# First version of a hand-synchronised embedding, three-layer CIN and top-MLP kernel over five engine streams

A Trainium2 kernel in raw Bass, reviewed for correctness before it was run.

## The reference

~~~python
import numpy as np
import jax
import jax.numpy as jnp
def _softmax(x, axis=-1):
    return jax.nn.softmax(x, axis=axis)
def _gelu(x):
    return jax.nn.gelu(x, approximate=True)
def _silu(x):
    return jax.nn.silu(x)
def _sigmoid(x):
    return jax.nn.sigmoid(x)
def _layernorm(x, axis=-1, eps=1e-05):
    m = jnp.mean(x, axis=axis, keepdims=True)
    v = jnp.var(x, axis=axis, keepdims=True)
    return (x - m) / jnp.sqrt(v + eps)
def _scatter_add(tgt, idx, src, axis=0):
    return tgt.at[idx].add(src)
def _segment_sum(src, seg, n):
    return jax.ops.segment_sum(src, seg, n)
kernel_name = 'mk_dlrm_tower_d1_rec_r8_9563c3'
def setup_inputs(seed: int=0):
    np.random.seed(seed)
    _w = jnp.asarray
    def _rec_inputs():
        import jax
        import jax.numpy as jnp
        _tk = jax.random.key(seed)
        dense_ctx = jax.random.normal(jax.random.fold_in(_tk, 190), (2048, 16), jnp.float32)
        ids = jnp.stack([jax.random.randint(jax.random.fold_in(_tk, 200 + f), (2048,), 0, v, jnp.int32) for f, v in enumerate([125000, 125000, 1250, 12500, 12500, 12500, 1000, 125000, 12500, 125000, 1250, 1250, 125000, 1250, 12500, 125000, 1000, 125000, 1250, 125000, 125000, 1000, 1250, 12500, 12500, 1250, 12500, 1250, 1250, 1000, 1250, 125000, 1250, 12500, 1250, 1000, 1250, 1250, 125000])], axis=1)
        tbl_0 = 0.05 * jax.random.normal(jax.random.fold_in(_tk, 500 + 0), (125000, 16), jnp.float32)
        tbl_1 = 0.05 * jax.random.normal(jax.random.fold_in(_tk, 500 + 1), (125000, 16), jnp.float32)
        tbl_2 = 0.05 * jax.random.normal(jax.random.fold_in(_tk, 500 + 2), (1250, 16), jnp.float32)
        tbl_3 = 0.05 * jax.random.normal(jax.random.fold_in(_tk, 500 + 3), (12500, 16), jnp.float32)
        tbl_4 = 0.05 * jax.random.normal(jax.random.fold_in(_tk, 500 + 4), (12500, 16), jnp.float32)
        tbl_5 = 0.05 * jax.random.normal(jax.random.fold_in(_tk, 500 + 5), (12500, 16), jnp.float32)
        tbl_6 = 0.05 * jax.random.normal(jax.random.fold_in(_tk, 500 + 6), (1000, 16), jnp.float32)
        tbl_7 = 0.05 * jax.random.normal(jax.random.fold_in(_tk, 500 + 7), (125000, 16), jnp.float32)
        tbl_8 = 0.05 * jax.random.normal(jax.random.fold_in(_tk, 500 + 8), (12500, 16), jnp.float32)
        tbl_9 = 0.05 * jax.random.normal(jax.random.fold_in(_tk, 500 + 9), (125000, 16), jnp.float32)
        tbl_10 = 0.05 * jax.random.normal(jax.random.fold_in(_tk, 500 + 10), (1250, 16), jnp.float32)
        tbl_11 = 0.05 * jax.random.normal(jax.random.fold_in(_tk, 500 + 11), (1250, 16), jnp.float32)
        tbl_12 = 0.05 * jax.random.normal(jax.random.fold_in(_tk, 500 + 12), (125000, 16), jnp.float32)
        tbl_13 = 0.05 * jax.random.normal(jax.random.fold_in(_tk, 500 + 13), (1250, 16), jnp.float32)
        tbl_14 = 0.05 * jax.random.normal(jax.random.fold_in(_tk, 500 + 14), (12500, 16), jnp.float32)
        tbl_15 = 0.05 * jax.random.normal(jax.random.fold_in(_tk, 500 + 15), (125000, 16), jnp.float32)
        tbl_16 = 0.05 * jax.random.normal(jax.random.fold_in(_tk, 500 + 16), (1000, 16), jnp.float32)
        tbl_17 = 0.05 * jax.random.normal(jax.random.fold_in(_tk, 500 + 17), (125000, 16), jnp.float32)
        tbl_18 = 0.05 * jax.random.normal(jax.random.fold_in(_tk, 500 + 18), (1250, 16), jnp.float32)
        tbl_19 = 0.05 * jax.random.normal(jax.random.fold_in(_tk, 500 + 19), (125000, 16), jnp.float32)
        tbl_20 = 0.05 * jax.random.normal(jax.random.fold_in(_tk, 500 + 20), (125000, 16), jnp.float32)
        tbl_21 = 0.05 * jax.random.normal(jax.random.fold_in(_tk, 500 + 21), (1000, 16), jnp.float32)
        tbl_22 = 0.05 * jax.random.normal(jax.random.fold_in(_tk, 500 + 22), (1250, 16), jnp.float32)
        tbl_23 = 0.05 * jax.random.normal(jax.random.fold_in(_tk, 500 + 23), (12500, 16), jnp.float32)
        tbl_24 = 0.05 * jax.random.normal(jax.random.fold_in(_tk, 500 + 24), (12500, 16), jnp.float32)
        tbl_25 = 0.05 * jax.random.normal(jax.random.fold_in(_tk, 500 + 25), (1250, 16), jnp.float32)
        tbl_26 = 0.05 * jax.random.normal(jax.random.fold_in(_tk, 500 + 26), (12500, 16), jnp.float32)
        tbl_27 = 0.05 * jax.random.normal(jax.random.fold_in(_tk, 500 + 27), (1250, 16), jnp.float32)
        tbl_28 = 0.05 * jax.random.normal(jax.random.fold_in(_tk, 500 + 28), (1250, 16), jnp.float32)
        tbl_29 = 0.05 * jax.random.normal(jax.random.fold_in(_tk, 500 + 29), (1000, 16), jnp.float32)
        tbl_30 = 0.05 * jax.random.normal(jax.random.fold_in(_tk, 500 + 30), (1250, 16), jnp.float32)
        tbl_31 = 0.05 * jax.random.normal(jax.random.fold_in(_tk, 500 + 31), (125000, 16), jnp.float32)
        tbl_32 = 0.05 * jax.random.normal(jax.random.fold_in(_tk, 500 + 32), (1250, 16), jnp.float32)
        tbl_33 = 0.05 * jax.random.normal(jax.random.fold_in(_tk, 500 + 33), (12500, 16), jnp.float32)
        tbl_34 = 0.05 * jax.random.normal(jax.random.fold_in(_tk, 500 + 34), (1250, 16), jnp.float32)
        tbl_35 = 0.05 * jax.random.normal(jax.random.fold_in(_tk, 500 + 35), (1000, 16), jnp.float32)
        tbl_36 = 0.05 * jax.random.normal(jax.random.fold_in(_tk, 500 + 36), (1250, 16), jnp.float32)
        tbl_37 = 0.05 * jax.random.normal(jax.random.fold_in(_tk, 500 + 37), (1250, 16), jnp.float32)
        tbl_38 = 0.05 * jax.random.normal(jax.random.fold_in(_tk, 500 + 38), (125000, 16), jnp.float32)
        _rk = jax.random.fold_in(_tk, 7)
        W_top1 = 0.0606339 * jax.random.normal(jax.random.fold_in(_tk, 801), (272, 512), jnp.float32)
        W_top2 = 0.0441942 * jax.random.normal(jax.random.fold_in(_tk, 802), (512, 256), jnp.float32)
        W_top3 = 0.0625 * jax.random.normal(jax.random.fold_in(_tk, 803), (256, 1), jnp.float32)
        b_top1 = jnp.zeros((512,), jnp.float32)
        b_top2 = jnp.zeros((256,), jnp.float32)
        return (dense_ctx, ids, tbl_0, tbl_1, tbl_2, tbl_3, tbl_4, tbl_5, tbl_6, tbl_7, tbl_8, tbl_9, tbl_10, tbl_11, tbl_12, tbl_13, tbl_14, tbl_15, tbl_16, tbl_17, tbl_18, tbl_19, tbl_20, tbl_21, tbl_22, tbl_23, tbl_24, tbl_25, tbl_26, tbl_27, tbl_28, tbl_29, tbl_30, tbl_31, tbl_32, tbl_33, tbl_34, tbl_35, tbl_36, tbl_37, tbl_38, W_top1, b_top1, W_top2, b_top2, W_top3)
    dense_ctx, ids, tbl_0, tbl_1, tbl_2, tbl_3, tbl_4, tbl_5, tbl_6, tbl_7, tbl_8, tbl_9, tbl_10, tbl_11, tbl_12, tbl_13, tbl_14, tbl_15, tbl_16, tbl_17, tbl_18, tbl_19, tbl_20, tbl_21, tbl_22, tbl_23, tbl_24, tbl_25, tbl_26, tbl_27, tbl_28, tbl_29, tbl_30, tbl_31, tbl_32, tbl_33, tbl_34, tbl_35, tbl_36, tbl_37, tbl_38, W_top1, b_top1, W_top2, b_top2, W_top3 = _rec_inputs()
    def _L0_rec_setup():
        import jax, jax.numpy as jnp
        import numpy as np
        B, F0, D = (256, 39, 16)
        LAYER_SIZES = [128, 128, 128]
        key = jax.random.key(seed)
        ks = jax.random.split(key, 1 + 2 * len(LAYER_SIZES))
        inputs = jax.random.normal(ks[0], (B, F0, D), dtype=jnp.float32)
        out = {'inputs': inputs}
        field_nums = [F0]
        for i, size in enumerate(LAYER_SIZES):
            fk = field_nums[-1]
            fan_in = F0 * fk
            scale = np.sqrt(2.0 / (fan_in + size)).astype(np.float32)
            out[f'w{i}'] = jax.random.normal(ks[1 + 2 * i], (F0, fk, size), dtype=jnp.float32) * scale
            out[f'b{i}'] = jnp.zeros((size,), dtype=jnp.float32)
            field_nums.append(size // 2)
        return out
    _L0_rec_all = _L0_rec_setup()
    _L0_rec_in = {k: v for k, v in _L0_rec_all.items() if k in ('w0', 'w1', 'w2', 'b0', 'b1', 'b2')}
    del _L0_rec_all
    return {'dense_ctx': dense_ctx, 'ids': ids, 'tbl_0': tbl_0, 'tbl_1': tbl_1, 'tbl_2': tbl_2, 'tbl_3': tbl_3, 'tbl_4': tbl_4, 'tbl_5': tbl_5, 'tbl_6': tbl_6, 'tbl_7': tbl_7, 'tbl_8': tbl_8, 'tbl_9': tbl_9, 'tbl_10': tbl_10, 'tbl_11': tbl_11, 'tbl_12': tbl_12, 'tbl_13': tbl_13, 'tbl_14': tbl_14, 'tbl_15': tbl_15, 'tbl_16': tbl_16, 'tbl_17': tbl_17, 'tbl_18': tbl_18, 'tbl_19': tbl_19, 'tbl_20': tbl_20, 'tbl_21': tbl_21, 'tbl_22': tbl_22, 'tbl_23': tbl_23, 'tbl_24': tbl_24, 'tbl_25': tbl_25, 'tbl_26': tbl_26, 'tbl_27': tbl_27, 'tbl_28': tbl_28, 'tbl_29': tbl_29, 'tbl_30': tbl_30, 'tbl_31': tbl_31, 'tbl_32': tbl_32, 'tbl_33': tbl_33, 'tbl_34': tbl_34, 'tbl_35': tbl_35, 'tbl_36': tbl_36, 'tbl_37': tbl_37, 'tbl_38': tbl_38, 'W_top1': W_top1, 'b_top1': b_top1, 'W_top2': W_top2, 'b_top2': b_top2, 'W_top3': W_top3, 'L0_rec_w0': _L0_rec_in['w0'], 'L0_rec_w1': _L0_rec_in['w1'], 'L0_rec_w2': _L0_rec_in['w2'], 'L0_rec_b0': _L0_rec_in['b0'], 'L0_rec_b1': _L0_rec_in['b1'], 'L0_rec_b2': _L0_rec_in['b2']}
def reference(dense_ctx, ids, tbl_0, tbl_1, tbl_2, tbl_3, tbl_4, tbl_5, tbl_6, tbl_7, tbl_8, tbl_9, tbl_10, tbl_11, tbl_12, tbl_13, tbl_14, tbl_15, tbl_16, tbl_17, tbl_18, tbl_19, tbl_20, tbl_21, tbl_22, tbl_23, tbl_24, tbl_25, tbl_26, tbl_27, tbl_28, tbl_29, tbl_30, tbl_31, tbl_32, tbl_33, tbl_34, tbl_35, tbl_36, tbl_37, tbl_38, W_top1, b_top1, W_top2, b_top2, W_top3, L0_rec_w0, L0_rec_w1, L0_rec_w2, L0_rec_b0, L0_rec_b1, L0_rec_b2):
    import jax
    import jax.numpy as jnp
    def _L0_rec_ref(inputs, w0, w1, w2, b0, b1, b2):
        import jax, jax.numpy as jnp
        import numpy as np
        B, F0, D = (256, 39, 16)
        LAYER_SIZES = [128, 128, 128]
        x0 = inputs
        xk = inputs
        params = [(w0, b0), (w1, b1), (w2, b2)]
        n_layers = len(params)
        direct = []
        for idx, (W, b) in enumerate(params):
            z = jnp.einsum('bhd,bkd,hks->bsd', x0, xk, W) + b[None, :, None]
            z = jax.nn.relu(z)
            if idx != n_layers - 1:
                half = z.shape[1] // 2
                xk = z[:, :half, :]
                direct.append(z[:, half:, :])
            else:
                direct.append(z)
        logit = jnp.sum(jnp.concatenate(direct, axis=1), axis=-1)
        return logit
    e = jnp.stack([tbl_0[ids[:, 0]], tbl_1[ids[:, 1]], tbl_2[ids[:, 2]], tbl_3[ids[:, 3]], tbl_4[ids[:, 4]], tbl_5[ids[:, 5]], tbl_6[ids[:, 6]], tbl_7[ids[:, 7]], tbl_8[ids[:, 8]], tbl_9[ids[:, 9]], tbl_10[ids[:, 10]], tbl_11[ids[:, 11]], tbl_12[ids[:, 12]], tbl_13[ids[:, 13]], tbl_14[ids[:, 14]], tbl_15[ids[:, 15]], tbl_16[ids[:, 16]], tbl_17[ids[:, 17]], tbl_18[ids[:, 18]], tbl_19[ids[:, 19]], tbl_20[ids[:, 20]], tbl_21[ids[:, 21]], tbl_22[ids[:, 22]], tbl_23[ids[:, 23]], tbl_24[ids[:, 24]], tbl_25[ids[:, 25]], tbl_26[ids[:, 26]], tbl_27[ids[:, 27]], tbl_28[ids[:, 28]], tbl_29[ids[:, 29]], tbl_30[ids[:, 30]], tbl_31[ids[:, 31]], tbl_32[ids[:, 32]], tbl_33[ids[:, 33]], tbl_34[ids[:, 34]], tbl_35[ids[:, 35]], tbl_36[ids[:, 36]], tbl_37[ids[:, 37]], tbl_38[ids[:, 38]]], axis=1)
    z = _L0_rec_ref(e, L0_rec_w0, L0_rec_w1, L0_rec_w2, L0_rec_b0, L0_rec_b1, L0_rec_b2)
    z = z.reshape(z.shape[0], -1)
    h = jnp.concatenate([z, dense_ctx], axis=1)
    h = jnp.maximum(h @ W_top1 + b_top1, 0.0)
    h = jnp.maximum(h @ W_top2 + b_top2, 0.0)
    y = h @ W_top3
    return y
_drawn_inputs = setup_inputs
def setup_inputs(seed=0):
    import zlib
    import numpy as np
    out = dict(_drawn_inputs(seed))
    spreads = {'b_top1': (0.0, 2.0),
     'b_top2': (0.0, 2.0),
     'L0_rec_b0': (0.0, 0.343),
     'L0_rec_b1': (0.0, 0.538),
     'L0_rec_b2': (0.0, 0.8)}
    factors = {'tbl_0': 8.0,
     'tbl_1': 8.0,
     'tbl_2': 8.0,
     'tbl_3': 8.0,
     'tbl_4': 8.0,
     'tbl_5': 8.0,
     'tbl_6': 8.0,
     'tbl_7': 8.0,
     'tbl_8': 8.0,
     'tbl_9': 8.0,
     'tbl_10': 8.0,
     'tbl_11': 8.0,
     'tbl_12': 8.0,
     'tbl_13': 8.0,
     'tbl_14': 8.0,
     'tbl_15': 8.0,
     'tbl_16': 8.0,
     'tbl_17': 8.0,
     'tbl_18': 8.0,
     'tbl_19': 8.0,
     'tbl_20': 8.0,
     'tbl_21': 8.0,
     'tbl_22': 8.0,
     'tbl_23': 8.0,
     'tbl_24': 8.0,
     'tbl_25': 8.0,
     'tbl_26': 8.0,
     'tbl_27': 8.0,
     'tbl_28': 8.0,
     'tbl_29': 8.0,
     'tbl_30': 8.0,
     'tbl_31': 8.0,
     'tbl_32': 8.0,
     'tbl_33': 8.0,
     'tbl_34': 8.0,
     'tbl_35': 8.0,
     'tbl_36': 8.0,
     'tbl_37': 8.0,
     'tbl_38': 8.0,
     'L0_rec_w0': 8.0,
     'L0_rec_w1': 6.27,
     'L0_rec_w2': 4.759,
     'dense_ctx': 8.0}
    for name, (base, spread) in spreads.items():
        noise = np.random.default_rng([zlib.crc32(name.encode()), seed]).standard_normal(out[name].shape)
        drawn = base * np.exp(spread * noise) if base else spread * noise
        out[name] = jnp.asarray(drawn.astype(out[name].dtype))
    for name, factor in factors.items():
        out[name] = (out[name] * factor).astype(out[name].dtype)
    return out
~~~

## The kernel

A first version; none has passed the check yet.

The kernel gathers 39 embeddings per sample, runs three compressed-interaction layers in 512-column chunks, and feeds the pooled features and the dense context to a three-layer MLP. Layer 0 uses the symmetry of the pair products: 20 cyclic shifts replace 39 by 39 pairs, with each weight added to its transposed partner. VectorE writes products into a four-slot ring that TensorE contracts, while ScalarE applies bias and ReLU. SP prefetches the next chunk's operands from a doubled DRAM copy of x0, and explicit semaphores with loop-dependent thresholds order everything.

~~~python
from contextlib import ExitStack
import concourse.bass as bass
from concourse import mybir
F32 = mybir.dt.float32
I32 = mybir.dt.int32
ALU = mybir.AluOpType
ACT = mybir.ActivationFunctionType
AX_X = mybir.AxisListType.X
P = 128
FIELDS = 39
D = 16
S = 128
HALF = S // 2
CH = 512
DC = CH // P
CPB = D // DC
GT = 4
RING = 4
SHIFTS = FIELDS // 2 + 1
JT = 3
T0 = -(-SHIFTS // JT)
ROWS0 = JT * FIELDS
LAST0 = (SHIFTS - JT * (T0 - 1)) * FIELDS
TK = -(-FIELDS // 2)
GK = TK // GT
FRONT = 2
BACK = GK - FRONT
G0 = [range(0, GT), range(GT, T0)]
PER = 2 * GK + len(G0)
TWICE = 2 * FIELDS
def build(nc, dense, ids, tables, w0, w1, w2, b0, b1, b2, wt1, bt1, wt2, bt2, wt3, eye, out):
    B = ids.shape[0]
    BLOCKS = B // P
    N = B * D
    BLOCK_N = P * D
    CHUNKS = BLOCKS * CPB
    H1 = wt1.shape[1]
    H2 = wt2.shape[1]
    M1, M2 = H1 // P, H2 // P
    assert w0.shape == (FIELDS, FIELDS, S) and GK * GT == TK and CPB == 4 and B % CH == 0
    ctx = ExitStack()
    with ctx:
        def sb(name, shape, dt=F32):
            return ctx.enter_context(nc.sbuf_tensor(name, shape, dt))
        def bank(name):
            return ctx.enter_context(nc.psum_tensor(name, [P, CH], F32))
        def sem(name):
            return ctx.enter_context(nc.semaphore(name))
        x0_rows = nc.dram_tensor("x0_rows", (TWICE, N), F32, kind="Internal")
        w0_sb = sb("w0_sb", [P, T0, S])
        w1_sb = sb("w1_sb", [P, TK, S])
        w2_sb = sb("w2_sb", [P, TK, S])
        bias_sb = sb("bias_sb", [P, 3])
        eye_sb = sb("eye_sb", [P, P])
        ids_sb = sb("ids_sb", [P, BLOCKS, FIELDS], I32)
        ids_cur = sb("ids_cur", [P, FIELDS], I32)
        emb = sb("emb", [P, FIELDS, D])
        x0_t = sb("x0_t", [FIELDS, BLOCK_N])
        pair0 = sb("pair0", [ROWS0, T0 + 1, CH])
        xh_front = sb("xh_front", [P, 2, FRONT * GT, CH])
        xh_back = sb("xh_back", [P, BACK * GT, CH])
        prod = sb("prod", [P, RING, GT, CH])
        direct01 = sb("direct01", [P, 2, CH])
        direct2 = sb("direct2", [P, 2, CH])
        part01 = sb("part01", [P, 2, P])
        part2 = sb("part2", [P, 2, P])
        sum01 = sb("sum01", [P, BLOCKS, P])
        sum2 = sb("sum2", [P, BLOCKS + 1, P])
        dense_sb = sb("dense_sb", [P, BLOCKS, dense.shape[1]])
        bt1_sb = sb("bt1_sb", [P, M1])
        bt2_sb = sb("bt2_sb", [P, M2])
        wt3_sb = sb("wt3_sb", [P, M2, 1])
        w0_swapped = prod[0:ROWS0, RING - 1, :, :].rearrange("p g n -> p (g n)")[:, 0:T0 * S] \
            .rearrange("p (t s) -> p t s", t=T0)
        wt1_sb = xh_front[:, 0, 0:2, :]
        wt1d_sb = xh_front[0:D, 0, 2, :]
        wt2_sb = xh_front[:, 0, 3:5, :].rearrange("p a n -> p (a n)").rearrange("p (k m) -> p k m", k=M1)
        dense_t = xh_back[0:D, 0:B // CH, :]
        h1 = xh_back[:, 4:4 + M1, :]
        h2 = xh_back[:, 8:8 + M2, :]
        y_sb = x0_t[0:1, 0:B]
        z = [bank(f"z{layer}") for layer in range(3)]
        xk = [None, bank("xk1"), bank("xk2")]
        turn = [bank("turn0"), bank("turn1")]
        s_ids = sem("ids_loaded")
        s_eye = sem("eye_loaded")
        s_w0 = sem("w0_loaded")
        s_w = sem("w12_loaded")
        s_small = sem("small_loaded")
        s_zeroed = sem("zeroed")
        s_w0sum = sem("w0_summed")
        s_idcur = sem("ids_copied")
        s_gather = sem("gathered")
        s_turn = sem("turned")
        s_turned = sem("turn_evacuated")
        s_x0 = sem("x0_stored")
        s_pair0 = sem("pair0_loaded")
        s_front = [sem("xh_front_loaded0"), sem("xh_front_loaded1")]
        s_back = [sem(f"xh_back_loaded{g}") for g in range(BACK)]
        s_prod = sem("products_made")
        s_free = sem("ring_slots_freed")
        s_act = [sem(f"layer{layer}_activated") for layer in range(3)]
        s_red01 = sem("direct01_reduced")
        s_red2 = sem("direct2_reduced")
        s_sum01 = sem("sum01_ready")
        s_sum2 = sem("sum2_ready")
        s_top = sem("top_weights_loaded")
        s_dt = sem("dense_turned")
        s_dte = sem("dense_t_ready")
        s_h1 = sem("h1_products")
        s_h1a = sem("h1_ready")
        s_h2 = sem("h2_products")
        s_h2a = sem("h2_ready")
        s_y = sem("y_products")
        s_ya = sem("y_ready")
        s_out = sem("out_stored")
        block = ctx.enter_context(nc.Block())
        LEAD = len(G0)
        PER_BLOCK = PER * CPB
        def start_of(t, c):
            return t * PER_BLOCK + (LEAD + c * PER)
        @block.sync
        def _(sp):
            sp.dma_start(ids_sb[:], ids.rearrange("(t p) f -> p t f", p=P)).then_inc(s_ids, 16)
            sp.dma_start(eye_sb[:], eye).then_inc(s_eye, 16)
            sp.wait_ge(s_zeroed, 1)
            for j in range(SHIFTS):
                t, p0 = j // JT, (j % JT) * FIELDS
                for wrap, lo, hi in ((0, 0, FIELDS - j), (1, FIELDS - j, FIELDS)):
                    if lo == hi:
                        continue
                    k0 = lo + j - wrap * FIELDS
                    step = [[(FIELDS + 1) * S, hi - lo], [1, S]]
                    sp.dma_start(w0_sb[p0 + lo:p0 + hi, t, :],
                                 bass.AP(w0.tensor, (lo * FIELDS + k0) * S, step)).then_inc(s_w0, 16)
                    if j:
                        sp.dma_start(w0_swapped[p0 + lo:p0 + hi, t, :],
                                     bass.AP(w0.tensor, (k0 * FIELDS + lo) * S, step)).then_inc(s_w0, 16)
            def store_x0(t):
                sp.wait_ge(s_turned, t * CPB + CPB)
                for copy in range(2):
                    rows = slice(copy * FIELDS, (copy + 1) * FIELDS)
                    sp.dma_start(x0_rows[rows, bass.ds(t * BLOCK_N, BLOCK_N)], x0_t[:]).then_inc(s_x0, 16)
            def load_pair0(n0):
                for jj in range(JT):
                    rows = slice(jj * FIELDS, (jj + 1) * FIELDS)
                    tiles = T0 if jj * FIELDS < LAST0 else T0 - 1
                    sp.dma_start(pair0[rows, 0:tiles, :],
                                 bass.AP(x0_rows, n0 + jj * N, [[N, FIELDS], [JT * N, tiles], [1, CH]])
                                 ).then_inc(s_pair0, 16)
                    sp.dma_start(pair0[rows, T0, :],
                                 bass.AP(x0_rows, n0, [[N, FIELDS], [1, CH]])).then_inc(s_pair0, 16)
            def load_xh(dst, tile, n0, done):
                for odd in range(2):
                    tiles = min(dst.shape[1], (FIELDS - odd + 1) // 2 - tile)
                    sp.dma_start(dst[odd * HALF:(odd + 1) * HALF, 0:tiles, :],
                                 bass.AP(x0_rows, n0 + (2 * tile + odd) * N, [[0, HALF], [2 * N, tiles], [1, CH]])
                                 ).then_inc(done, 16)
            def load_back(g, n0):
                load_xh(xh_back[:, g * GT:(g + 1) * GT, :], (FRONT + g) * GT, n0, s_back[g])
            store_x0(0)
            sp.wait_ge(s_x0, 32)
            load_pair0(0)
            load_xh(xh_front[:, 0], 0, 0, s_front[0])
            for g in range(BACK):
                load_back(g, 0)
            sp.dma_start(w1_sb[:, 0:TK - 1, :], w1.rearrange("h k s -> (h k) s")[0:(TK - 1) * P, :]
                         .rearrange("(t p) s -> p t s", p=P)).then_inc(s_w, 16)
            sp.dma_start(w1_sb[0:HALF, TK - 1, :], w1[FIELDS - 1]).then_inc(s_w, 16)
            sp.dma_start(w2_sb[:, 0:TK - 1, :], w2.rearrange("h k s -> (h k) s")[0:(TK - 1) * P, :]
                         .rearrange("(t p) s -> p t s", p=P)).then_inc(s_w, 16)
            sp.dma_start(w2_sb[0:HALF, TK - 1, :], w2[FIELDS - 1]).then_inc(s_w, 16)
            def step(t, c):
                at = start_of(t, c)
                n0 = t * BLOCK_N + (c + 1) * CH
                if c == 2:
                    store_x0(t + 1)
                if c == CPB - 1:
                    sp.wait_ge(s_x0, t * 32 + 64)
                sp.wait_ge(s_prod, at)
                load_pair0(n0)
                load_xh(xh_front[:, (c + 1) % 2], 0, n0, s_front[(c + 1) % 2])
                for g in range(BACK):
                    sp.wait_ge(s_prod, at + GK + LEAD + FRONT + g + 1)
                    load_back(g, n0)
            with sp.Fori(0, BLOCKS - 1) as t:
                for c in range(CPB):
                    step(t, c)
            for c in range(CPB - 1):
                at = start_of(BLOCKS - 1, c)
                n0 = (BLOCKS - 1) * BLOCK_N + (c + 1) * CH
                sp.wait_ge(s_prod, at)
                load_pair0(n0)
                load_xh(xh_front[:, (c + 1) % 2], 0, n0, s_front[(c + 1) % 2])
                for g in range(BACK):
                    sp.wait_ge(s_prod, at + GK + LEAD + FRONT + g + 1)
                    load_back(g, n0)
            sp.dma_start(wt1_sb, wt1[0:2 * P, :].rearrange("(k p) m -> p k m", p=P)).then_inc(s_top, 16)
            sp.dma_start(wt1d_sb, wt1[2 * P:2 * P + D, :]).then_inc(s_top, 16)
            sp.dma_start(wt2_sb, wt2.rearrange("(k p) m -> p k m", p=P)).then_inc(s_top, 16)
            sp.wait_ge(s_ya, B // CH)
            sp.dma_start(out.rearrange("b o -> o b"), y_sb).then_inc(s_out, 16)
            sp.wait_ge(s_out, 16)
        @block.gpsimd
        def _(pool):
            def gather(t):
                pool.tensor_copy(ids_cur[:], ids_sb[:, bass.ds(t, 1), :]).then_inc(s_idcur, 1)
                pool.wait_ge(s_idcur, t + 1)
                for f in range(FIELDS):
                    pool.indirect_dma_start(emb[:, f, :], None, tables[f],
                                            bass.IndirectOffsetOnAxis(ap=ids_cur[:, f:f + 1], axis=0)
                                            ).then_inc(s_gather, 16)
            pool.wait_ge(s_ids, 16)
            gather(0)
            with pool.Fori(1, BLOCKS) as t:
                pool.wait_ge(s_gather, t * (16 * FIELDS))
                pool.wait_ge(s_turn, t * CPB)
                gather(t)
        @block.scalar
        def _(act):
            for n, b in enumerate((b0, b1, b2)):
                act.dma_start(bias_sb[:, n:n + 1], b.rearrange("(s o) -> s o", o=1)).then_inc(s_small, 16)
            act.dma_start(bt1_sb[:], bt1.rearrange("(m p) -> p m", p=P), allow_slow_non_contiguous=True).then_inc(s_small, 16)
            act.dma_start(bt2_sb[:], bt2.rearrange("(m p) -> p m", p=P), allow_slow_non_contiguous=True).then_inc(s_small, 16)
            act.dma_start(wt3_sb[:], wt3.rearrange("(k p) o -> p k o", p=P), allow_slow_non_contiguous=True).then_inc(s_small, 16)
            act.dma_start(dense_sb[:], dense.rearrange("(t p) c -> p t c", p=P)).then_inc(s_small, 16)
            def evacuate_turn(t, r):
                act.wait_ge(s_turn, t * CPB + (r + 1))
                act.activation(x0_t[:, r * CH:(r + 1) * CH], turn[r % 2][0:FIELDS, :], ACT.Copy).then_inc(s_turned, 1)
            def relu(dst, layer, lo, hi):
                return act.activation(dst, z[layer][lo:hi, :], ACT.Relu, bias=bias_sb[lo:hi, layer:layer + 1])
            def activate0(slot):
                relu(xk[1][0:HALF, :], 0, 0, HALF)
                relu(xk[1][HALF:S, :], 0, 0, HALF)
                relu(direct01[0:HALF, slot, :], 0, HALF, S).then_inc(s_act[0], 1)
            for r in range(CPB):
                evacuate_turn(0, r)
            act.wait_ge(s_small, 7 * 16)
            act.wait_ge(s_free, RING + LEAD)
            activate0(0)
            def step(t, c, last=False):
                at = start_of(t, c)
                done1 = at + GK
                done0 = done1 if last else done1 + LEAD
                act.wait_ge(s_free, done1 + RING)
                act.wait_ge(s_prod, at)
                relu(xk[2][0:HALF, :], 1, 0, HALF)
                relu(xk[2][HALF:S, :], 1, 0, HALF)
                relu(direct01[HALF:S, c % 2, :], 1, HALF, S).then_inc(s_act[1], 1)
                if c == 1 and not last:
                    if not isinstance(t, int) or t < BLOCKS - 1:
                        act.wait_ge(s_x0, t * 32 + 32)
                        evacuate_turn(t + 1, 0)
                        evacuate_turn(t + 1, 1)
                if not last:
                    act.wait_ge(s_free, done0 + RING)
                    act.wait_ge(s_prod, done1)
                    if c % 2:
                        act.wait_ge(s_red01, t * 2 + (c + 1) // 2)
                    activate0((c + 1) % 2)
                if c == 1 and (not isinstance(t, int) or t < BLOCKS - 1):
                    evacuate_turn(t + 1, 2)
                    evacuate_turn(t + 1, 3)
                act.wait_ge(s_free, done0 + GK + RING)
                if c % 2 == 0:
                    act.wait_ge(s_red2, t * 2 + c // 2 + 1)
                relu(direct2[:, c % 2, :], 2, 0, S).then_inc(s_act[2], 1)
            with act.Fori(0, BLOCKS - 1) as t:
                for c in range(CPB):
                    step(t, c)
            for c in range(CPB):
                step(BLOCKS - 1, c, last=c == CPB - 1)
            for r in range(B // CH):
                act.wait_ge(s_dt, r + 1)
                act.activation(dense_t[:, r, :], turn[r % 2][0:D, :], ACT.Copy).then_inc(s_dte, 1)
            for q in range(B // CH):
                for m in range(M1):
                    act.wait_ge(s_h1, q * M1 + m + 1)
                    if q:
                        act.wait_ge(s_h2, q * M2)
                    act.activation(h1[:, m, :], z[m % 2][:], ACT.Relu, bias=bt1_sb[:, m:m + 1]).then_inc(s_h1a, 1)
                for m in range(M2):
                    act.wait_ge(s_h2, q * M2 + m + 1)
                    if q:
                        act.wait_ge(s_y, q)
                    act.activation(h2[:, m, :], xk[1 + m][:], ACT.Relu, bias=bt2_sb[:, m:m + 1]).then_inc(s_h2a, 1)
                act.wait_ge(s_y, q + 1)
                act.activation(y_sb[:, q * CH:(q + 1) * CH], z[2][0:1, :], ACT.Copy).then_inc(s_ya, 1)
        @block.vector
        def _(dve):
            dve.memset(w0_swapped, 0.0).then_inc(s_zeroed, 1)
            dve.memset(pair0[:, T0 - 1, :], 0.0).then_inc(s_zeroed, 1)
            dve.memset(xh_back[HALF:S, BACK * GT - 1, :], 0.0).then_inc(s_zeroed, 1)
            dve.memset(direct2[:], 0.0)
            dve.memset(part2[:], 0.0).then_inc(s_zeroed, 1)
            dve.wait_ge(s_w0, 16 * (4 * (SHIFTS - 1) + 1))
            dve.tensor_tensor(w0_sb[0:ROWS0, 0:T0 - 1, :], w0_sb[0:ROWS0, 0:T0 - 1, :],
                              w0_swapped[:, 0:T0 - 1, :], ALU.add)
            dve.tensor_tensor(w0_sb[0:LAST0, T0 - 1, :], w0_sb[0:LAST0, T0 - 1, :],
                              w0_swapped[0:LAST0, T0 - 1, :], ALU.add).then_inc(s_w0sum, 1)
            dve.wait_ge(s_w0sum, 1)
            for _slot in range(RING):
                dve.memset(part01[:, 0, 0:1], 0.0).then_inc(s_free, 1)
            def multiply(number, rel, xh, other, rows):
                tiles = xh.shape[1]
                dve.wait_ge(s_free, number + 1)
                dve.tensor_tensor(prod[0:rows, rel % RING, 0:tiles, :], xh,
                                  other.unsqueeze(1).broadcast_to([rows, tiles, CH]),
                                  ALU.mult).then_inc(s_prod, 1)
            def layer0(number, rel, chunk):
                dve.wait_ge(s_pair0, chunk * (16 * 2 * JT) + 16 * 2 * JT)
                for n, tiles in enumerate(G0):
                    multiply(number + n, rel + n, pair0[:, tiles.start:tiles.stop, :], pair0[:, T0, :], ROWS0)
            def layer12(number, rel, c, src):
                for g in range(GK):
                    if g < FRONT:
                        tiles = xh_front[:, c % 2, g * GT:(g + 1) * GT, :]
                    else:
                        tiles = xh_back[:, (g - FRONT) * GT:(g - FRONT + 1) * GT, :]
                    multiply(number + g, rel + g, tiles, src[:], P)
            def reduce(dst, src, done):
                dve.tensor_reduce(dst, src[:].rearrange("p s (d b) -> p b (s d)", b=P), AX_X, ALU.add).then_inc(done, 1)
            layer0(0, 0, 0)
            def step(t, c, last=False):
                at = start_of(t, c)
                rel = LEAD + c * PER
                chunk = t * CPB + c
                dve.wait_ge(s_act[0], chunk + 1)
                dve.wait_ge(s_front[c % 2], t * (32 * CPB // 2) + (c // 2 + 1) * 32)
                for g in range(GK):
                    if g >= FRONT:
                        dve.wait_ge(s_back[g - FRONT], chunk * 32 + 32)
                    tiles = (xh_front[:, c % 2, g * GT:(g + 1) * GT, :] if g < FRONT
                             else xh_back[:, (g - FRONT) * GT:(g - FRONT + 1) * GT, :])
                    multiply(at + g, rel + g, tiles, xk[1][:], P)
                if c == 0:
                    dve.wait_ge(s_act[2], chunk)
                    reduce(part2[:, 1, :], direct2, s_red2)
                    dve.wait_ge(s_red2, t * 2 + 1)
                    dve.tensor_tensor(sum2[:, bass.ds(t, 1), :], part2[:, 0:1, :], part2[:, 1:2, :],
                                      ALU.add).then_inc(s_sum2, 1)
                if c == 2:
                    dve.wait_ge(s_act[2], chunk)
                    reduce(part2[:, 0, :], direct2, s_red2)
                n = GK
                if not last:
                    layer0(at + n, rel + n, chunk + 1)
                    n += LEAD
                dve.wait_ge(s_act[1], chunk + 1)
                if c % 2:
                    reduce(part01[:, c // 2, :], direct01, s_red01)
                layer12(at + n, rel + n, c, xk[2])
                if c == CPB - 1:
                    dve.wait_ge(s_red01, t * 2 + 2)
                    dve.tensor_tensor(sum01[:, bass.ds(t, 1), :], part01[:, 0:1, :], part01[:, 1:2, :],
                                      ALU.add).then_inc(s_sum01, 1)
            with dve.Fori(0, BLOCKS - 1) as t:
                for c in range(CPB):
                    step(t, c)
            for c in range(CPB):
                step(BLOCKS - 1, c, last=c == CPB - 1)
            dve.wait_ge(s_act[2], CHUNKS)
            reduce(part2[:, 1, :], direct2, s_red2)
            dve.wait_ge(s_red2, 2 * BLOCKS + 1)
            dve.tensor_tensor(sum2[:, BLOCKS, :], part2[:, 0, :], part2[:, 1, :], ALU.add).then_inc(s_sum2, 1)
        @block.tensor
        def _(pe):
            def turn_round(t, r):
                for q in range(DC):
                    mm = pe.transpose(turn[r % 2][0:FIELDS, q * P:(q + 1) * P], emb[:, :, r * DC + q], eye_sb[:])
                mm.then_inc(s_turn, 1)
            def sum_group(number, rel, layer, weights, tiles, first, last, tail):
                pe.wait_ge(s_prod, number + 1)
                rows = ROWS0 if layer == 0 else P
                for n, tile in enumerate(tiles):
                    k = tail if last and n == len(tiles) - 1 else rows
                    mm = pe.matmul(z[layer][:], weights[0:k, tile, :], prod[0:k, rel % RING, n, :],
                                   start=first and n == 0, stop=last and n == len(tiles) - 1)
                mm.then_inc(s_free, 1)
            def layer0(number, rel):
                for n, tiles in enumerate(G0):
                    sum_group(number + n, rel + n, 0, w0_sb, tiles, n == 0, n == LEAD - 1, LAST0)
            def layer12(number, rel, layer, weights):
                for g in range(GK):
                    sum_group(number + g, rel + g, layer, weights, range(g * GT, (g + 1) * GT),
                              g == 0, g == GK - 1, HALF)
            pe.wait_ge(s_eye, 16)
            pe.wait_ge(s_gather, 16 * FIELDS)
            for r in range(CPB):
                if r >= 2:
                    pe.wait_ge(s_turned, r - 1)
                turn_round(0, r)
            pe.wait_ge(s_w0sum, 1)
            layer0(0, 0)
            pe.wait_ge(s_w, 16 * 4)
            def step(t, c, last=False):
                at = start_of(t, c)
                rel = LEAD + c * PER
                chunk = t * CPB + c
                turns = c == 1 and (not isinstance(t, int) or t < BLOCKS - 1)
                pe.wait_ge(s_act[1], chunk)
                layer12(at, rel, 1, w1_sb)
                if turns:
                    pe.wait_ge(s_gather, t * (16 * FIELDS) + 2 * 16 * FIELDS)
                    for r in range(2):
                        pe.wait_ge(s_turned, t * CPB + (CPB + r - 1))
                        turn_round(t + 1, r)
                n = GK
                if not last:
                    pe.wait_ge(s_act[0], chunk + 1)
                    layer0(at + n, rel + n)
                    n += LEAD
                if turns:
                    for r in range(2, CPB):
                        pe.wait_ge(s_turned, t * CPB + (CPB + r - 1))
                        turn_round(t + 1, r)
                pe.wait_ge(s_act[2], chunk)
                layer12(at + n, rel + n, 2, w2_sb)
            with pe.Fori(0, BLOCKS - 1) as t:
                for c in range(CPB):
                    step(t, c)
            for c in range(CPB):
                step(BLOCKS - 1, c, last=c == CPB - 1)
            pe.wait_ge(s_small, 7 * 16)
            for r in range(B // CH):
                if r >= 2:
                    pe.wait_ge(s_dte, r - 1)
                for q in range(DC):
                    mm = pe.transpose(turn[r % 2][0:D, q * P:(q + 1) * P], dense_sb[:, r * DC + q, :], eye_sb[:])
                mm.then_inc(s_dt, 1)
            pe.wait_ge(s_top, 3 * 16)
            pe.wait_ge(s_sum01, BLOCKS)
            pe.wait_ge(s_sum2, BLOCKS + 1)
            pe.wait_ge(s_act[2], CHUNKS)
            for q in range(B // CH):
                blocks = slice(q * DC, (q + 1) * DC)
                cin2 = slice(q * DC + 1, (q + 1) * DC + 1)
                pe.wait_ge(s_dte, q + 1)
                for m in range(M1):
                    if q * M1 + m >= 2:
                        pe.wait_ge(s_h1a, q * M1 + m - 1)
                    cols = slice(m * P, (m + 1) * P)
                    pe.matmul(z[m % 2][:], wt1_sb[:, 0, cols],
                              sum01[:, blocks, :].rearrange("p t b -> p (t b)"), start=True, stop=False)
                    pe.matmul(z[m % 2][:], wt1_sb[:, 1, cols],
                              sum2[:, cin2, :].rearrange("p t b -> p (t b)"), start=False, stop=False)
                    pe.matmul(z[m % 2][:], wt1d_sb[:, cols], dense_t[:, q, :],
                              start=False, stop=True).then_inc(s_h1, 1)
                for m in range(M2):
                    if q:
                        pe.wait_ge(s_h2a, q * M2 - M2 + m + 1)
                    for k in range(M1):
                        pe.wait_ge(s_h1a, q * M1 + k + 1)
                        mm = pe.matmul(xk[1 + m][:], wt2_sb[:, k, m * P:(m + 1) * P], h1[:, k, :],
                                       start=k == 0, stop=k == M1 - 1)
                    mm.then_inc(s_h2, 1)
                if q:
                    pe.wait_ge(s_ya, q)
                pe.wait_ge(s_h2a, (q + 1) * M2)
                for k in range(M2):
                    mm = pe.matmul(z[2][0:1, :], wt3_sb[:, k, :], h2[:, k, :], start=k == 0, stop=k == M2 - 1)
                mm.then_inc(s_y, 1)
_TABLES = [f"tbl_{f}" for f in range(FIELDS)]
_INS = ["dense_ctx", "ids", *_TABLES, "L0_rec_w0", "L0_rec_w1", "L0_rec_w2", "L0_rec_b0", "L0_rec_b1",
        "L0_rec_b2", "W_top1", "b_top1", "W_top2", "b_top2", "W_top3"]
def kernel(**inputs):
    import numpy as np
    import concourse.bacc as bacc
    from concourse.bass_utils import run_bass_kernel_spmd
    nc = bacc.Bacc("TRN2", target_bir_lowering=False, num_devices=1)
    arrays, aps = {}, {}
    for name in _INS:
        a = np.ascontiguousarray(inputs[name])
        arrays[f"in_{name}_dram"] = a
        aps[name] = nc.dram_tensor(f"in_{name}_dram", a.shape, mybir.dt.from_np(a.dtype), kind="ExternalInput").ap()
    arrays["in_eye_dram"] = np.eye(P, dtype=np.float32)
    eye = nc.dram_tensor("in_eye_dram", (P, P), F32, kind="ExternalInput").ap()
    out = nc.dram_tensor("out_0_dram", (inputs["ids"].shape[0], 1), F32, kind="ExternalOutput").ap()
    rest = [aps[name] for name in _INS[2 + FIELDS:]]
    build(nc, aps["dense_ctx"], aps["ids"], [aps[name] for name in _TABLES], *rest, eye, out)
    r = run_bass_kernel_spmd(nc, [arrays], core_ids=[0])
    return r.results[0]["out_0_dram"]
~~~

## The check

The check is the build for the chip, then a run in the instruction-level simulator with its race detector on. The run must end, and the outputs must be finite and agree with the reference within bounds. The ways it can end:

A. it passes
B. a data race: two accesses to the same memory (SBUF, PSUM or DRAM) that nothing orders, a PSUM bank conflict among them
C. a semaphore race: a wait that different increments can meet, or an increment or clear that is not ordered with a wait and can change what the wait sees
D. deadlock or hang: instructions wait on each other for ever, whether the build finds the cycle, the simulator stops, or the run times out
E. NaN or inf turns up in an output or on the way
F. wrong values: finite, but they differ from the reference by more than the check allows
G. a read of memory that was never written or still holds another tile's data, or an access out of bounds
H. the build refuses the kernel: no space, an operand or instruction that the hardware rules do not allow, or a check of the builder such as low-precision accumulation
I. the chip stops the program with an error

## The review, before the run

**Least trusted place: start-up zeroing against the first loads.** VectorE issues these in order:
- `dve.memset(w0_swapped, 0.0).then_inc(s_zeroed, 1)`
- `dve.memset(pair0[:, T0 - 1, :], 0.0).then_inc(s_zeroed, 1)`
- the `xh_back` memset, then the `direct2` and `part2` memsets

The only wait on that semaphore anywhere is `sp.wait_ge(s_zeroed, 1)`, and the first memset alone satisfies it.

SP later runs `load_pair0(0)`. For jj = 0 and 1, `tiles` is 7, so the DMAs write `pair0[0:78, 0:7, :]`. The second memset covers `pair0[0:117, 6, :]`, so both write rows 0..77 of tile 6.

SP's path to that load is `store_x0(0)`, which waits `s_turned` ≥ 4, then `s_x0` ≥ 32. `s_turned` comes from ScalarE, which waits `s_turn`. TensorE's first turns wait `s_eye`, `s_gather` and `s_turned`, and GpSimd waits `s_ids`. VectorE is nowhere in this chain; TensorE's `s_w0sum` wait comes only after the turns.

The write-write pair is therefore unordered. In time the memset comes far ahead of 39 gathers, so values would look right, but a happens-before detector should report it. A threshold of 2 before the load would close it.

**Neighbouring memsets.** For the last `xh_back` group, odd rows load `min(4, 19 - 16)` = 3 tiles. Rows 64..127 of tile 11 are thus never written by DMA, and there is no overlap. `direct2` is safe: ScalarE waits `s_red2` ≥ 1 before its first write.

**Product ring.** Four VectorE increments seed `s_free`, then TensorE adds one per group. Product n waits n+1, which means group n-4 is finished. 48 products per block is a multiple of 4, so `rel % RING` holds over loop trips.

**Prefetch.**
- `pair0` gets 6 DMAs = 96 per chunk, matching `chunk * 96 + 96`.
- Each front and back load adds 32, and the thresholds match.
- Overwrites wait `s_prod` ≥ `at` for `pair0` and the front buffer, and `at + 7 + 2 + g + 1` for the back groups. These are the last readers.

**Weights.** `s_w0` expects 77 DMAs: 1 for shift 0 and 4 for each of 19 others. This matches. Shifts 18 and 19 fill 78 rows of tile 6, and the tail matmul uses 78.

**PSUM.** There are seven banks. `z[0..2]` are rewritten only after `s_act`. `xk[1]` and `xk[2]` are rewritten after `s_prod` ≥ `at + 5` and `at`. Turn banks alternate under `s_turned`. Each accumulation starts with `start=True`, and no two groups share a bank while open.

**x0 path.** `x0_t` is overwritten after `s_x0` ≥ 32t+32. The next block's loads wait 32t+64. `emb` and `ids_cur` wait for the previous turns and gathers.

**Reductions.** `part2[:, 0]` holds chunks 0 and 1, and `part2[:, 1]` holds chunks 2 and 3, added one block late. `cin2` shifts by one accordingly. Final counts are `s_red2` 33, `s_sum2` 17 and `s_sum01` 16, all matching their waits.

**MLP tail.** The `wt1` and `wt2` weights alias `xh_front[:, 0]`, loaded after chunk 62's last product. `dense_t`, `h1` and `h2` alias `xh_back` after TensorE has consumed every product. `y_sb` over `x0_t` is ordered through SP, `s_top` and `s_y`. The `s_h1a`, `s_h2`, `s_h2a`, `s_y` and `s_ya` thresholds are consistent.

**Deadlock.** At c = 1 the order is layer 1, turns 0–1, layer 0, turns 2–3 on both TensorE and ScalarE. SP waits for the turns only at c = 2. No cycle was found.

**Space and legality.** SBUF comes to about 173 KB per partition, under the roughly 208 KiB that the Trainium skill's SBUF page calls usable. Each VectorE instruction has at most one PSUM input, and partition starts on compute engines are 0 or 64. A small doubt is `tensor_copy(ids_cur[:], ids_sb[:, bass.ds(t, 1), :])`, with shapes [128,39] and [128,1,39].

**Numerics.** All fp32; the pair symmetry is exact up to rounding.

Chances: A 15%, B 68%, C 3%, D 3%, E 1%, F 2%, G 2%, H 5%, I 1%.

Forecast: B.

## The result

The version failed with a data race.

~~~text
RaceCondition: Single-core race (core 0)
WRITE(part01) without proper synchronization with prior op WRITE(part01) which is DVE instruction #8, but this WRITE is only synchronized with DVE instructions through #7.
Prior Instruction I-1044 : DVE Memset wait:S[w0_summed]>=1 out=[dt.float32@part01_set:[[256, 128], [1, 1]]] mode=Const constant=0  update:S[ring_slots_freed]++1
Current Instruction I-1045 : DVE Memset out=[dt.float32@part01_set:[[256, 128], [1, 1]]] mode=Const constant=0  update:S[ring_slots_freed]++1
~~~

## The repair

A later version passed the same check. Against the failing version:

~~~diff
--- before.py
+++ after.py
@@ -90,6 +90,7 @@
         s_zeroed = sem("zeroed")
         s_w0sum = sem("w0_summed")
         s_idcur = sem("ids_copied")
+        s_blocks = sem("blocks_begun")
         s_gather = sem("gathered")
         s_turn = sem("turned")
         s_turned = sem("turn_evacuated")
@@ -160,6 +161,7 @@
                 load_xh(xh_back[:, g * GT:(g + 1) * GT, :], (FRONT + g) * GT, n0, s_back[g])
             store_x0(0)
             sp.wait_ge(s_x0, 32)
+            sp.wait_ge(s_zeroed, 4)
             load_pair0(0)
             load_xh(xh_front[:, 0], 0, 0, s_front[0])
             for g in range(BACK):
@@ -206,6 +208,7 @@
             def gather(t):
                 pool.tensor_copy(ids_cur[:], ids_sb[:, bass.ds(t, 1), :]).then_inc(s_idcur, 1)
                 pool.wait_ge(s_idcur, t + 1)
+                pool.sem_inc(s_blocks, 1)
                 for f in range(FIELDS):
                     pool.indirect_dma_start(emb[:, f, :], None, tables[f],
                                             bass.IndirectOffsetOnAxis(ap=ids_cur[:, f:f + 1], axis=0)
@@ -236,6 +239,7 @@
             for r in range(CPB):
                 evacuate_turn(0, r)
             act.wait_ge(s_small, 7 * 16)
+            act.wait_ge(s_zeroed, 4)
             act.wait_ge(s_free, RING + LEAD)
             activate0(0)
             def step(t, c, last=False):
@@ -258,13 +262,13 @@
                     if c % 2:
                         act.wait_ge(s_red01, t * 2 + (c + 1) // 2)
                     activate0((c + 1) % 2)
-                if c == 1 and (not isinstance(t, int) or t < BLOCKS - 1):
-                    evacuate_turn(t + 1, 2)
-                    evacuate_turn(t + 1, 3)
                 act.wait_ge(s_free, done0 + GK + RING)
                 if c % 2 == 0:
                     act.wait_ge(s_red2, t * 2 + c // 2 + 1)
                 relu(direct2[:, c % 2, :], 2, 0, S).then_inc(s_act[2], 1)
+                if c == 1 and (not isinstance(t, int) or t < BLOCKS - 1):
+                    evacuate_turn(t + 1, 2)
+                    evacuate_turn(t + 1, 3)
             with act.Fori(0, BLOCKS - 1) as t:
                 for c in range(CPB):
                     step(t, c)
@@ -299,8 +303,7 @@
             dve.tensor_tensor(w0_sb[0:LAST0, T0 - 1, :], w0_sb[0:LAST0, T0 - 1, :],
                               w0_swapped[0:LAST0, T0 - 1, :], ALU.add).then_inc(s_w0sum, 1)
             dve.wait_ge(s_w0sum, 1)
-            for _slot in range(RING):
-                dve.memset(part01[:, 0, 0:1], 0.0).then_inc(s_free, 1)
+            dve.sem_inc(s_free, RING)
             def multiply(number, rel, xh, other, rows):
                 tiles = xh.shape[1]
                 dve.wait_ge(s_free, number + 1)
@@ -365,7 +368,7 @@
             dve.tensor_tensor(sum2[:, BLOCKS, :], part2[:, 0, :], part2[:, 1, :], ALU.add).then_inc(s_sum2, 1)
         @block.tensor
         def _(pe):
-            def turn_round(t, r):
+            def turn_round(r):
                 for q in range(DC):
                     mm = pe.transpose(turn[r % 2][0:FIELDS, q * P:(q + 1) * P], emb[:, :, r * DC + q], eye_sb[:])
                 mm.then_inc(s_turn, 1)
@@ -389,7 +392,7 @@
             for r in range(CPB):
                 if r >= 2:
                     pe.wait_ge(s_turned, r - 1)
-                turn_round(0, r)
+                turn_round(r)
             pe.wait_ge(s_w0sum, 1)
             layer0(0, 0)
             pe.wait_ge(s_w, 16 * 4)
@@ -398,24 +401,26 @@
                 rel = LEAD + c * PER
                 chunk = t * CPB + c
                 turns = c == 1 and (not isinstance(t, int) or t < BLOCKS - 1)
+                if turns:
+                    pe.wait_ge(s_gather, t * (16 * FIELDS) + 2 * 16 * FIELDS)
+                    pe.wait_ge(s_turned, t * CPB + CPB)
                 pe.wait_ge(s_act[1], chunk)
                 layer12(at, rel, 1, w1_sb)
                 if turns:
-                    pe.wait_ge(s_gather, t * (16 * FIELDS) + 2 * 16 * FIELDS)
-                    for r in range(2):
-                        pe.wait_ge(s_turned, t * CPB + (CPB + r - 1))
-                        turn_round(t + 1, r)
+                    turn_round(0)
+                    turn_round(1)
                 n = GK
                 if not last:
                     pe.wait_ge(s_act[0], chunk + 1)
                     layer0(at + n, rel + n)
                     n += LEAD
                 if turns:
-                    for r in range(2, CPB):
-                        pe.wait_ge(s_turned, t * CPB + (CPB + r - 1))
-                        turn_round(t + 1, r)
+                    pe.wait_ge(s_turned, t * CPB + (CPB + 2))
                 pe.wait_ge(s_act[2], chunk)
                 layer12(at + n, rel + n, 2, w2_sb)
+                if turns:
+                    turn_round(2)
+                    turn_round(3)
             with pe.Fori(0, BLOCKS - 1) as t:
                 for c in range(CPB):
                     step(t, c)
~~~

## Which parts matter

Each of these was run through the same check:

- only the part of the repair at lines 93 to 163 (from `s_gather = sem("gathered")`) of the failing version: failed with a data race, as before
- only the part of the repair at lines 261 to 268 (from `if c == 1 and (not isinstance(t, int) or t < BLOCKS - 1):`) of the failing version: failed with a data race, as before
- the repair without its part at lines 209 to 239 (from `for f in range(FIELDS):`) of the failing version: passed the check
- the repair without its part at lines 261 to 268 (from `if c == 1 and (not isinstance(t, int) or t < BLOCKS - 1):`) of the failing version: passed the check

## Why

The reported fault is the way the product ring is primed:

`for _slot in range(RING):`
`dve.memset(part01[:, 0, 0:1], 0.0).then_inc(s_free, 1)`

The loop wants four increments of `s_free` and uses a memset to carry each. The address does not depend on `_slot`, so four VectorE instructions write the same column of `part01`. No wait stands between them. The increments go to `s_free`, and VectorE first waits on that semaphore later, inside `multiply`.

The instruction numbers fit. Before the loop, VectorE issues five memsets (`w0_swapped`, `pair0`, `xh_back`, `direct2`, `part2`) and two adds into `w0_sb`, seven instructions in all. The second add increments `s_w0sum`, and `dve.wait_ge(s_w0sum, 1)` follows. The first seed memset is therefore instruction #8, printed as I-1044 with `wait:S[w0_summed]>=1`. The second, I-1045, has no wait of its own. It is known to follow "DVE instructions through #7" only, and #8 wrote the same bytes. The detector did not take program order on VectorE as ordering here, so it reported an unordered write after a write. The earlier seven raise no such report among themselves: their outputs are disjoint, and the adds' inputs are ordered through SP's loads and `s_w0`.

The repair removes this with `dve.sem_inc(s_free, RING)`. It raises the semaphore by four and writes no memory, so the reported pair no longer exists. The memsets were needed for nothing else: `part01[:, 0, :]` is written in full by `reduce` before `sum01` reads it. This removes the conflicting accesses; it does not hide them from the detector.

The runs of parts limit what the other edits can claim:

- The part with `sp.wait_ge(s_zeroed, 4)` and the declaration of `s_blocks`, alone, still fails with a data race. The SP wait does not cure the reported fault.
- The ScalarE reorder of `evacuate_turn(t + 1, 2)` and `evacuate_turn(t + 1, 3)`, alone, still fails. The repair without it passes, so the pass does not depend on it.
- The repair without the part holding `pool.sem_inc(s_blocks, 1)` and `act.wait_ge(s_zeroed, 4)` passes. Nothing printed waits on `s_blocks`. ScalarE already follows the zeroing through `s_free`, which TensorE raises only after `s_w0sum`.

Two things stay open. First, by reading, the memset of `pair0[:, T0 - 1, :]` and the first `load_pair0(0)` are unordered in the failing version, because `sp.wait_ge(s_zeroed, 1)` covers only the first memset. The new SP wait orders them. Whether the detector would have reported that pair once the seed memsets were gone is not run. Second, the TensorE edits, which move the transposes and strengthen their waits, were never run alone or left out. The old `s_turned` thresholds look sufficient by reading.

The `sem_inc` line alone was not run either. The message and the code tie it to the reported pair, but whether it suffices for a pass is not settled.

## On a chip

The reported pair should do no harm on a chip: all four memsets write zero to the same bytes, so any order leaves the same value, and `reduce` overwrites the column before `sum01` reads it. This rests on the code; no chip run is shown.

## The review in hindsight

The letter was right but the site was not the one reported. The review pointed at the `pair0` memset against the first load. The run with only the part holding `sp.wait_ge(s_zeroed, 4)` still failed with a data race, so that pair was not the whole fault.

The gap is at "Four VectorE increments seed `s_free`, then TensorE adds one per group." The count is right, but the review treated the seeds as pure counts and checked the total against the waits. It did not ask what the instructions carrying those increments write. Reading `part01[:, 0, 0:1]` inside `for _slot in range(RING)` shows an address without `_slot`, and four back-to-back writers with no wait between them. The kernel elsewhere puts a wait between dependent VectorE instructions, as in `dve.wait_ge(s_red2, t * 2 + 1)` before the `sum2` add. That was a hint that program order on the engine is not relied on.

The ordering argument for `pair0` holds by reading: no VectorE increment lies on SP's path beyond the first memset, and the repair adds a wait there. No run shows whether the detector would report it.

## What to carry to other kernels

In hand-synchronised code, check every instruction for what it writes, including those issued only to carry a semaphore increment; here the detector reported two VectorE writes to the same bytes with no wait between them, even though both write zero. A `sem_inc` touches no memory and can prime a counter without such a write; check that no wait takes it as a sign that earlier instructions on that engine have finished, unless a wait or an explicit drain on that engine covers them before it. When several initialisers raise one semaphore, compare each wait's threshold with the position of the initialiser it must cover.
